# A change to a kernel

A Trainium2 kernel in raw Bass. Each change is traced through the code before it is run; then its result is given, and at the end why.

## The inputs

From the reference program:

~~~python
kernel_name = 'mk_hybrid_d1_jaxref_r8_6d8276'
~~~

The reference program's inputs, by name, type and shape:

~~~text
L0_attn_a_x: float32 [4, 1024, 256]
L0_attn_a_W_rvk: float32 [768, 256]
L0_attn_a_W_out: float32 [256, 256]
L0_attn_a_time_decay: float32 [256]
L0_attn_a_time_first: float32 [256]
L0_attn_b_wq: float32 [256, 256]
L0_attn_b_bq: float32 [256]
L0_attn_b_wk: float32 [256, 256]
L0_attn_b_bk: float32 [256]
L0_attn_b_wv: float32 [256, 256]
L0_attn_b_bv: float32 [256]
L0_attn_b_wg: float32 [256, 256]
L0_attn_b_bg: float32 [256]
L0_attn_b_wo: float32 [256, 256]
L0_attn_b_bo: float32 [256]
L0_attn_b_gn_w: float32 [256]
L0_attn_b_gn_b: float32 [256]
L0_attn_b_gamma: float32 [16]
L0_ffn_router_w: float32 [256, 64]
L0_ffn_router_bias: float32 [64]
L0_ffn_wg: float32 [64, 256, 64]
L0_ffn_wu: float32 [64, 256, 64]
L0_ffn_wd: float32 [64, 64, 256]
L0_ffn_swg: float32 [2, 256, 256]
L0_ffn_swu: float32 [2, 256, 256]
L0_ffn_swd: float32 [2, 256, 256]
~~~

## The kernel

This version passes the check below. Parts that the changes do not touch are left out, as marked.

~~~python
from contextlib import ExitStack
import concourse.bass as bass
from concourse import mybir
P = 128
F32 = mybir.dt.float32
BF16 = mybir.dt.bfloat16
I32 = mybir.dt.int32
U32 = mybir.dt.uint32
ALU = mybir.AluOpType
ACT = mybir.ActivationFunctionType
AX_X = mybir.AxisListType.X
EPS = 1e-5
class Arena:
    def __init__(self, tensor, floats):
        self.tensor, self.floats, self.at = tensor, floats, 0
    def take(self, *shape, at=None):
        n = 1
        for s in shape:
            n *= s
        start = self.at if at is None else at
        assert start + n <= self.floats, (start, n, self.floats)
        if at is None:
            self.at += n
        piece = self.tensor[:, start:start + n]
        if len(shape) == 2:
            piece = piece.rearrange("p (a b) -> p a b", a=shape[0])
        if len(shape) == 3:
            piece = piece.rearrange("p (a b c) -> p a b c", a=shape[0], b=shape[1])
        if len(shape) == 4:
            piece = piece.rearrange("p (a b c d) -> p a b c d", a=shape[0], b=shape[1], c=shape[2])
        return piece
class Sems:
    def __init__(self, nc, ctx, phase):
        self.nc, self.phase, self.known = nc, phase, {}
        ctx.callback(self.release)
    def __call__(self, name):
        if name not in self.known:
            self.known[name] = self.nc.alloc_semaphore(name=f"{self.phase}_{name}")
# ... lines 39 to 42 left out
class Chain:
    def __init__(self, engine, sem, per_turn=0, turn=0, before=0):
        self.engine, self.sem, self.n = engine, sem, 0
        self.base = per_turn * turn + before
# ... lines 47 to 54 left out
def one_tile(ap, t):
    names = " ".join("abc"[:len(ap.shape) - 2])
    return ap[(slice(None), bass.ds(t, 1)) + (slice(None),) * (len(ap.shape) - 2)].rearrange(
        f"p o {names} -> p (o {names.split()[0]}) {' '.join(names.split()[1:])}")
def time_mix(nc, k, x, w_rvk, w_out, time_decay, time_first):
    B, T, C = x.shape
    TB = T // P
    CH = C // P
    N = 512
# ... lines 64 to 66 left out
    RING = 4
    R_MIN = 36.0
    assert T == 2 * N and CH == 2 and BLK == 4 and 2 * C == N
    arena = k.arena
    arena.at = 0
# ... lines 72 to 87 left out
    delta = arena.take(RING, N)
    wa = arena.take(RING, N)
    wb = arena.take(RING, N)
    a2 = arena.take(RING, N)
    b2 = arena.take(RING, N)
    er = arena.take(RING, N)
    vs = arena.take(RING, N)
    num = arena.take(RING, N)
# ... lines 96 to 100 left out
    with ExitStack() as ctx:
        sem = Sems(nc, ctx, "mix")
        rkv = [[ctx.enter_context(nc.psum_tensor(f"mix_{g}{c}", [P, N], F32)) for g in "kvr"] for c in range(2)]
        banks = [ctx.enter_context(nc.psum_tensor(f"mix_{g}", [P, N], F32)) for g in ("tp", "op")]
        block = ctx.enter_context(nc.Block())
        @block.sync
        def _(sp):
# ... lines 108 to 114 left out
        def _(act):
# ... lines 116 to 124 left out
            def copy_transposes(g):
                for c in range(CH):
                    act.wait_ge(sem("tp_full"), CH * g + c + 1)
                    act.activation(xnt[:, g % 2, c, :], banks[c][:, :], ACT.Copy).then_inc(sem("tp_read"), 1)
            def exps(n):
                c, i = place(n)[2], n % RING
                _, pv, pr = rkv[n % 2]
# ... lines 132 to 135 left out
                steps.step(act.activation(vs[:, i, :], pv[:, :], ACT.Copy))
# ... lines 137 to 147 left out
            def invert(n):
                i = n % RING
# ... lines 150 to 163 left out
        def _(pe):
            pe.wait_ge(k.const_ready, k.CONSTS)
            def transposes(g):
                for c in range(CH):
# ... lines 168 to 171 left out
                    for j in range(BLK):
                        if c == 0:
                            pe.wait_ge(sem("xn_ready"), BLK * g + j + 1)
                        last = pe.transpose(banks[c][:, j * P:(j + 1) * P], xn[:, g % 2, j, c * P:(c + 1) * P], k.ident[:, :])
                    last.then_inc(sem("tp_full"), 1)
            def project(n):
# ... lines 178 to 181 left out
                for which, bank in zip((2, 1, 0), rkv[n % 2]):
                    at = which * C + c * P
                    for half in range(CH):
                        last = pe.matmul(bank[:, :], wrvk[:, half, at:at + P], xnt[:, g % 2, half, :],
                                         start=half == 0, stop=half == CH - 1)
                last.then_inc(sem("rkv_ready"), 1)
            def output(g):
                pe.wait_ge(sem("y_ready"), CH * (g + 1))
                for i, bank in enumerate(banks):
# ... lines 191 to 193 left out
                    for j in range(2):
                        at = (2 * i + j) * P
                        for half in range(CH):
                            last = pe.matmul(bank[:, j * C:(j + 1) * C], yt[:, g % 2, half, at:at + P], wout[:, half, :],
                                             start=half == 0, stop=half == CH - 1)
                    last.then_inc(sem("op_full"), 1)
# ... lines 200 to 212 left out
        def _(pool):
# ... lines 214 to 219 left out
            def sums(n):
                b, h, c = place(n)
                i, before = n % RING, slice(h * N, (h + 1) * N)
                pool.wait_ge(sem("pq_ready"), n + 1)
                pool.wait_ge(sem("exp1"), n + 1)
                pool.tensor_tensor(num[:, i, :], wa[:, i, :], p[:, b % 2, c, before], ALU.mult)
                steps.step(pool.tensor_tensor(wa[:, i, :], wa[:, i, :], q[:, b % 2, c, before], ALU.mult))
                steps.step(pool.tensor_tensor(vs[:, i, :], wb[:, i, :], vs[:, i, :], ALU.mult))
# ... lines 228 to 231 left out
                pool.tensor_tensor(wa[:, i, :], wa[:, i, :], er[:, i, :], ALU.mult).then_inc(sem("sums_ready"), 1)
# ... lines 233 to 239 left out
        def _(dve):
            dve.memset(r_min, R_MIN).then_inc(sem("setup"), 1)
            for c in range(CH):
                dve.memset(o[:, c, 0:1], -1e38).then_inc(sem("setup"), 1)
                for turn in range(2):
                    dve.memset(p[:, turn, c, 0:1], 0.0).then_inc(sem("setup"), 1)
                    dve.memset(q[:, turn, c, 0:1], 0.0).then_inc(sem("setup"), 1)
            SETUP = 1 + 5 * CH
            steps = Chain(dve, sem("steps"))
            def leads():
# ... lines 250 to 252 left out
                steps.step(dve.tensor_scalar(fall, decay, -1.0, None, ALU.mult))
                steps.link(dve.tensor_tensor(lead, first, decay, ALU.subtract))
                steps.link(dve.tensor_scalar(minus_lead, lead, -1.0, None, ALU.mult))
# ... lines 256 to 265 left out
            def normalise(g):
# ... lines 267 to 269 left out
                for j in range(BLK):
                    dve.tensor_scalar(xn[:, g % 2, j, :], k.res[:, BLK * g + j, :], moments[:, g, j, 0:1],
                                      rstd[:, g, j:j + 1], ALU.subtract, ALU.mult).then_inc(sem("xn_ready"), 1)
            def differences(n):
                _, h, c = place(n)
                before, after = slice(h * N, (h + 1) * N), slice(h * N + 1, (h + 1) * N + 1)
# ... lines 276 to 279 left out
                dve.scalar_tensor_tensor(delta[:, n % RING, :], pk[:, :], decay[:, c:c + 1], o[:, c, before],
                                         ALU.add, ALU.subtract).then_inc(sem("delta_ready"), 1)
            def states(n):
                b, h, c = place(n)
                i, after, start = n % RING, slice(h * N + 1, (h + 1) * N + 1), slice(h * N, h * N + 1)
                dve.wait_ge(sem("exp2"), n + 1)
                steps.step(dve.tensor_tensor(bv2, b2[:, i, :], vs[:, i, :], ALU.mult))
                steps.step(dve.tensor_tensor_scan(q[:, b % 2, c, after], a2[:, i, :], b2[:, i, :], q[:, b % 2, c, start],
                                                  ALU.mult, ALU.add))
                dve.wait_ge(sem("steps"), steps.n - 1)
                steps.link(dve.tensor_tensor_scan(p[:, b % 2, c, after], a2[:, i, :], bv2, p[:, b % 2, c, start],
                                                  ALU.mult, ALU.add))
                dve.sem_inc(sem("pq_ready"), 1)
            def outputs(n):
                dve.wait_ge(sem("inverse"), n + 1)
                dve.tensor_tensor(yt[:, n // CH % 2, n % CH, :], num[:, n % RING, :], wa[:, n % RING, :], ALU.mult)\
# ... lines 296 to 323 left out
class Slots:
    NO_PAIR = 2.0
    TAIL = 4
    def __init__(self, nc, tokens, width, experts, choices):
# ... lines 328 to 332 left out
        self.expert = nc.dram_tensor("slots_expert", (self.tiles,), I32, kind="Internal").ap()
class Choices:
    def __init__(self, k, sem, ring):
        self.k, self.sem, self.ring = k, sem, ring
# ... lines 337 to 342 left out
    def add_pair(self, dve, pair, turn, place):
        k = self.k
        for i in range(self.K):
            for j in range(2):
                if i == 0:
                    dve.wait_ge(self.sem(f"in{place + j}"), 16 * turn + 16)
# ... lines 349 to 351 left out
                weight = k.gate[:, bass.ds(2 * pair + j, 1), i:i + 1].rearrange("p o i -> p (o i)")
                dve.scalar_tensor_tensor(tile, self.ring[:, place + j, i, :], weight, tile, ALU.mult, ALU.add)\
# ... lines 354 to 356 left out
def experts(nc, k, phase, zeroed, router_w, router_bias, w_gu, w_d, sw_gu, sw_d, out=None):
    NT, D = k.res.shape[1], k.res.shape[2]
    E = router_w.shape[1]
    F = w_d.shape[1]
    K = 4
    KH = D // P
    BLK = 4
    N = BLK * P
# ... lines 365 to 368 left out
    arena = k.arena
    arena.at = 0
# ... lines 371 to 373 left out
    wd = arena.take(E, D, at=0)
# ... lines 375 to 379 left out
    wgu = arena.take(KH, E, 2 * F)
    after_big = arena.at
    arena.at = big
    hot = [arena.take(NT * E // 2).bitcast(BF16).rearrange("p (t e) -> p t e", e=E) for _ in range(K)]
# ... lines 384 to 386 left out
    before = arena.take(E, NT)
# ... lines 388 to 397 left out
    tile_expert = arena.take(2)
    tile_expert_i = arena.take(2).bitcast(I32)
    passed = arena.take(2, E)
    assert arena.at <= after_big
    arena.at = after_big
    slot = arena.take(NT, K).bitcast(I32)
    pair = arena.take(NT, K).bitcast(I32)
    gate = k.gate
    expert_row = arena.take(NX).bitcast(I32)
    at_experts = arena.at
    logit = arena.take(NT, E)
    choice = arena.take(NT, 8)
    sgu = arena.take(KH, 2 * SH * P)
    sd = arena.take(SH, D)
    rw = arena.take(KH, E)
    bias = arena.take(BLK, E)
    stats = arena.take(BLK, 6)
    moments = arena.take(2, BLK, 2)
    rstd = arena.take(2, BLK)
    xs_at = arena.at
    xs = arena.take(2, BLK, D)
    xst_at = arena.at
    xst = arena.take(KH, N)
    biased = arena.take(BLK, E)
    row_max = arena.take(BLK)
    best = arena.take(BLK, 8)
    which = arena.take(BLK, 8).bitcast(U32)
    assert SH <= 2 * BLK * D // N
    sg = arena.take(2, N, at=xst_at)
    sht = arena.take(SH, N, at=xs_at)
    arena.at = at_experts
    XRING, YRING = 8, 4
    xin = arena.take(XRING, 2, W)
    goes_to = arena.take(XRING, 2).bitcast(I32)
    xt = arena.take(2, 2 * KH * P)
    weights = arena.take(2, 2, KH, 2 * F)
# ... lines 434 to 439 stand in the diff
    with ExitStack() as ctx:
        sem = Sems(nc, ctx, phase + "_route")
        tp = [ctx.enter_context(nc.psum_tensor(f"{phase}_tp{h}", [P, N], F32)) for h in range(KH)]
        lg = ctx.enter_context(nc.psum_tensor(f"{phase}_lg", [P, BLK, E], F32))
        ranks = ctx.enter_context(nc.psum_tensor(f"{phase}_ranks", [P, 2, BLK * E], F32))
        gate_ps = [ctx.enter_context(nc.psum_tensor(f"{phase}_gate{i}", [P, N], F32)) for i in range(2)]
        up_ps = [ctx.enter_context(nc.psum_tensor(f"{phase}_up{i}", [P, N], F32)) for i in range(2)]
        down_ps = [bank[:, :].rearrange("p (j d) -> p j d", d=D) for bank in tp]
        SUMS = K - 1
        block = ctx.enter_context(nc.Block())
        @block.sync
        def _(sp):
            sp.dma_start(rw, router_w.rearrange("(h p) n -> p h n", p=P)).then_inc(sem("rw"), 16)
            for j in range(BLK):
                sp.dma_start(bias[:, j, :], router_bias.rearrange("(o e) -> o e", o=1).to_broadcast([P, E]))\
                    .then_inc(sem("rw"), 16)
            sp.dma_start(sgu, sw_gu.rearrange("(h p) n -> p h n", p=P)).then_inc(sem("shared_w"), 16)
            sp.dma_start(sd, sw_d.rearrange("(j p) n -> p j n", p=P)).then_inc(sem("shared_w"), 16)
            sp.wait_ge(sem("tile_expert"), 1)
            sp.dma_start(slots.expert.rearrange("(p j) -> p j", j=2), tile_expert_i[0:NX // 2])\
                .then_inc(sem("expert_out"), 16)
            sp.wait_ge(sem("expert_out"), 16)
            sp.dma_start(expert_row[0:1], slots.expert.rearrange("(o n) -> o n", o=1)).then_inc(sem("expert_in"), 16)
            sp.wait_ge(sem("dispatched"), 1)
            sp.dma_start(wgu, w_gu.rearrange("(h p) e n -> p h e n", p=P)).then_inc(sem("wgu"), 16)
            def load_down(first, end):
                sp.dma_start(wd[0:F, first:end], w_d[first:end].rearrange("e f d -> f e d")).then_inc(sem("wd"), 16)
            sp.wait_ge(sem("scattered0"), 16 * K * NT // 2)
            load_down(0, WD_HALF)
            sp.wait_ge(sem("gu_full"), SH * (NB - 1))
            load_down(WD_XNT, WD_LAST)
            sp.wait_ge(sem("gu_full"), SH * NB)
            load_down(WD_LAST, E)
            sp.wait_ge(sem("scattered1"), 16 * K * NT // 2)
            load_down(WD_HALF, WD_XNT)
            sp.wait_ge(sem("expert_in"), 16)
            sp.wait_ge(sem("wgu"), 16)
            sp.wait_ge(sem("wd"), 4 * 16)
        @block.tensor
        def _(pe):
            pe.wait_ge(sem("rw"), 16 * (1 + BLK))
            def score(n, place):
                for h in range(KH):
                    pe.wait_ge(sem("tp_read"), KH * n + h + 1)
                    for j in range(BLK):
                        if h == 0:
                            pe.wait_ge(sem("xs_ready"), BLK * n + j + 1)
                        last = pe.transpose(tp[h][:, j * P:(j + 1) * P], xs[:, place, j, h * P:(h + 1) * P], k.ident[:, :])
                    last.then_inc(sem("tp_full"), 1)
                pe.wait_ge(sem("xst_ready"), KH * n + KH)
                pe.wait_ge(sem("lg_read"), n + 1)
                for j in range(BLK):
                    for h in range(KH):
                        last = pe.matmul(lg[:, j, :], xst[:, h, j * P:(j + 1) * P], rw[:, h, :],
                                         start=h == 0, stop=h == KH - 1)
                last.then_inc(sem("lg_full"), 1)
            def rank(n):
                pe.wait_ge(sem("sum_steps"), SUMS * (n + 1))
                pe.wait_ge(sem("counts_read"), 2 * n + 2)
                here = bass.ds(n * BLK * E, BLK * E)
# ... lines 500 to 502 left out
            def gate_up(n, j):
                pe.wait_ge(sem("sht_ready"), SH * n + j + 1)
                for bank, at in ((gate_ps[j % 2], j * P), (up_ps[j % 2], (SH + j) * P)):
                    for h in range(KH):
                        last = pe.matmul(bank[:, :], sgu[:, h, at:at + P], xnt[:, h, bass.ds(N * n, N)],
                                         start=h == 0, stop=h == KH - 1)
                last.then_inc(sem("gu_full"), 1)
            def down(n):
                for j, ms in ((0, range(SH - 1)), (2, range(SH - 1)), (0, [SH - 1]), (1, range(SH)),
# ... lines 512 to 515 left out
                    for m in ms:
                        last = pe.matmul(down_ps[j // 2][:, j % 2, :], sht[:, m, j * P:(j + 1) * P], sd[:, m, :],
                                         start=m == 0, stop=m == SH - 1, skip_group_check=True)
                    if j % 2 == 1:
                        last.then_inc(sem("down_full"), 1)
# ... lines 521 to 540 left out
        def _(act):
# ... lines 542 to 544 left out
            def transposed(n, place, is_first=False):
                if not is_first:
                    act.wait_ge(sem("lg_full"), n)
                for h in range(KH):
                    act.wait_ge(sem("tp_full"), KH * n + h + 1)
                    act.activation(xst[:, h, :], tp[h][:, :], ACT.Copy).then_inc(sem("xst_ready"), 1)
                    act.activation(xnt[:, h, bass.ds(N * n, N)], tp[h][:, :], ACT.Copy).then_inc(sem("tp_read"), 1)
                act.activation(xn[:, bass.ds(BLK * n, BLK), 0:D], xs[:, place], ACT.Copy).then_inc(sem("xn_kept"), 1)
            def exp(n):
                act.wait_ge(sem("shifted"), n + 1)
                tiles = logit[:, bass.ds(BLK * n, BLK), :]
                act.activation(tiles, tiles, ACT.Exp).then_inc(sem("exps"), 1)
            def keep_counts(n):
                tiles = bass.ds(BLK * n, BLK)
                act.wait_ge(sem("counted"), n + 1)
                act.sem_inc(sem("counts_come"), 1)
                act.activation(pos[:, tiles, :], ranks[:, 0, :].rearrange("p (t e) -> p t e", e=E), ACT.Copy)\
                    .then_inc(sem("counts_read"), 1)
                act.activation(count[:, :, tiles], ranks[:, 1, :].rearrange("p (t e) -> p e t", e=E), ACT.Copy)\
# ... lines 564 to 589 left out
        def _(pool):
# ... lines 591 to 597 left out
            def add_choices(n):
                steps = Chain(pool, sem("sum_steps"), SUMS, n)
                tiles = bass.ds(BLK * n, BLK)
# ... lines 601 to 619 left out
            pool.iota(pair, [[K * P, NT], [1, K]], base=0, channel_multiplier=K).then_inc(sem("pair"), 1)
            pool.memset(xn[:, :, D + 1:W], 0.0).then_inc(sem("pair"), 1)
            pool.wait_ge(sem("pair"), 2)
            pool.wait_ge(sem("xn_kept"), NB)
            HALF = NT // 2
            for i in range(K):
                pool.wait_ge(sem("slots_ready"), i + 1)
                for half in range(2):
                    if i:
                        pool.wait_ge(sem(f"scattered{half}"), 16 * HALF * i)
                    tiles = slice(half * HALF, (half + 1) * HALF)
# ... lines 631 to 633 left out
                    for t in range(half * HALF, (half + 1) * HALF):
                        pool.indirect_dma_start(out=slots.x, in_=xn[:, t, :], in_offset=None,
                                                out_offset=bass.IndirectOffsetOnAxis(ap=slot[:, t, i:i + 1], axis=0))\
# ... lines 637 to 640 left out
        def _(dve):
# ... lines 642 to 656 left out
            def normalise(n, place, xs_used=True):
# ... lines 658 to 662 left out
                for j in range(BLK):
                    dve.tensor_scalar(xs[:, place, j, :], one_tile(k.res, BLK * n + j), moments[:, place, j, 0:1],
                                      rstd[:, place, j:j + 1], ALU.subtract, ALU.mult).then_inc(sem("xs_ready"), 1)
            def choose(n):
                steps = Chain(dve, sem("top_steps"), 2 * BLK + 4, n)
                tiles = bass.ds(BLK * n, BLK)
# ... lines 669 to 690 left out
            def multiply(n, j):
                dve.wait_ge(sem("sg_ready"), SH * n + j + 1)
                dve.tensor_tensor(sht[:, j, :], sg[:, j % 2, :], up_ps[j % 2][:, :], ALU.mult)\
                    .then_inc(sem("sht_ready"), 1)
            def add_down(n):
                for j in range(2):
                    dve.wait_ge(sem("down_full"), 2 * n + j + 1)
                    tiles = k.res[:, bass.ds(BLK * n + 2 * j, 2), :]
# ... lines 699 to 724 left out
            c.link(dve.tensor_tensor_scan(before.rearrange("p e t -> p (e t)"), restart.rearrange("p e t -> p (e t)"),
                                          count.rearrange("p e t -> p (e t)"), 0.0, ALU.mult, ALU.add))
# ... lines 727 to 730 left out
            c.link(dve.tensor_tensor_scan(ends, restart[:, 0, 1:2].to_broadcast([P, E]), tiles_f, 0.0,
                                          ALU.mult, ALU.add))
            c.link(dve.tensor_tensor(base, ends, tiles_f, ALU.subtract))
            c.link(dve.tensor_scalar(base, base, float(P), None, ALU.mult))
# ... lines 735 to 738 left out
            for i in range(K):
                c.link(dve.tensor_tensor(picked, hot[i], pos, ALU.mult))
# ... lines 741 to 749 left out
                    multiply(1, 0)
                if i == 1:
                    multiply(1, 2)
                if i == 3:
                    add_down(1)
                    multiply(2, 0)
            dve.wait_ge(sem("tile_no"), 1)
            HALF = NX // 2
            c.link(dve.tensor_tensor(passed[0:HALF], tile_no[0:HALF].unsqueeze(2).to_broadcast([HALF, 2, E]),
                                     ends[0:HALF].unsqueeze(1).to_broadcast([HALF, 2, E]), ALU.is_ge))
            c.link(dve.tensor_reduce(tile_expert[0:HALF], passed[0:HALF], AX_X, ALU.add))
            c.link(dve.tensor_scalar(tile_expert_i[0:HALF], tile_expert[0:HALF], float(E - 1), None, ALU.min))
            dve.sem_inc(sem("tile_expert"), 1)
            dve.wait_ge(sem("exps"), NB)
            for i in range(K):
                if i < 2:
                    multiply(2, i + 1)
                c.link(dve.tensor_tensor(picked, hot[i], logit, ALU.mult))
                if i == 1:
                    multiply(2, 3)
                if i == 3:
                    multiply(3, 0)
                c.link(dve.tensor_reduce(gate[:, :, i], picked, AX_X, ALU.add))
                if i == 2:
                    add_down(2)
            multiply(3, 1)
            multiply(3, 2)
            c.link(dve.tensor_reduce(gate_sum, gate, AX_X, ALU.add))
            c.link(dve.reciprocal(gate_sum, gate_sum))
            multiply(3, 3)
            c.link(dve.tensor_tensor(gate, gate, gate_sum.unsqueeze(2).to_broadcast([P, NT, K]), ALU.mult))
            dve.sem_inc(sem("dispatched"), 1)
            add_down(3)
            with dve.Fori(4, NB) as n:
                for j in range(SH):
                    multiply(n, j)
                add_down(n)
# ... lines 787 to 794 stand in the diff
        LAG = 3
        assert NP % RING == 0
        block = ctx.enter_context(nc.Block())
        def all_steps(engine, step, lag):
            for s in range(RING):
                step(0, s, s)
            with engine.Fori(1, NP // RING) as g:
                for r in range(RING):
                    step(g, r, None)
            for s in range(NP, NP + lag):
                step(s // RING, s % RING, s)
        def pair_of(g, r, s, back):
            if s is not None and not 0 <= s - back < NP:
                return None
            turn = g if r >= back else g - 1
            place = (r - back) % RING
            return RING * turn + place, turn, place
        def load_experts(engine, held, g, pairs):
            row = expert_row[0:1, bass.ds(2 * (RING * g + pairs[0]), 2 * len(pairs))]
            _, values = nc.values_load_multi_w_load_instructions(
                row, engines=[engine], min_val=0, max_val=E - 1,
                skip_runtime_bounds_check_because="tile_expert is a count of experts, cut off at E - 1")
            for at, pair in enumerate(pairs):
                held[pair] = values[2 * at:2 * at + 2]
        @block.sync
        def _(sp):
            def step(g, r, s):
                n, _, place = pair_of(g, r, s, 0)
                if s is None:
                    sp.wait_ge(sem("xt_full"), n + 1 - XRING)
                    sp.wait_ge(sem("numbers_kept"), n + 1 - XRING)
                sp.dma_start(xin[:, place], x_v[bass.ds(n, 1)].rearrange("s p t d -> p (s t) d"))\
                    .then_inc(sem(f"x_in{place}"), 16)
            all_steps(sp, step, 0)
            for place in range(YRING):
                sp.wait_ge(sem(f"y_out{place}"), 32 * NP // YRING)
        @block.gpsimd
        def _(pool):
            for n in range(NP):
                pool.wait_ge(sem("numbers_kept"), n + 1)
                pool.wait_ge(sem("y_read"), 2 + n + 1)
                for j in range(2):
                    pool.indirect_dma_start(
                        out=slots.y, in_=ytile[:, n % YRING, j, :], in_offset=None, bounds_check=slots.pairs - 1,
                        oob_is_err=False, out_offset=bass.IndirectOffsetOnAxis(
                            ap=goes_to[:, n % XRING, j:j + 1], axis=0))\
# ... lines 841 to 852 stand in the diff
                    pe.wait_ge(sem(f"x_in{place}"), 16 * turn + 16)
                    pe.wait_ge(sem("xt_read"), n + 1)
                    for j in range(2):
                        for h in range(KH):
                            last = pe.transpose(xt_ps[place % 2][:, (j * KH + h) * P:(j * KH + h + 1) * P],
                                                xin[:, place, j, h * P:(h + 1) * P], k.ident[:, :])
                    last.then_inc(sem("xt_full"), 1)
                pair = pair_of(g, r, s, 1)
                if pair is not None:
                    n, turn, place = pair
                    pe.wait_ge(sem("weights_ready"), 2 * (n + 1))
                    pe.wait_ge(sem("xt_read"), 2 + n + 1)
                    pe.wait_ge(sem("ht_ready"), n + 1)
                    for j in range(2):
                        for h in range(KH):
                            last = pe.matmul(h_ps[place % 2][:, j * P:(j + 1) * P], weights[:, place % 2, j, h, :],
                                             xt[:, place % 2, (j * KH + h) * P:(j * KH + h + 1) * P],
                                             start=h == 0, stop=h == KH - 1)
                    last.then_inc(sem("h_full"), 1)
# ... lines 872 to 891 stand in the diff
                    act.wait_ge(sem("xt_full"), n + 1)
                    if s is None or s >= 2:
                        act.wait_ge(sem("h_full"), n - 1)
                    act.activation(xt[:, place % 2], xt_ps[place % 2][:, :], ACT.Copy).then_inc(sem("xt_read"), 1)
                pair = pair_of(g, r, s, 1)
                if pair is not None:
                    n, turn, place = pair
                    act.wait_ge(sem("h_full"), n + 1)
# ... lines 900 to 906 stand in the diff
            dve.sem_inc(sem("y_read"), 2)
            held = {}
            def step(g, r, s):
                if r in (0, RING // 2) and (s is None or s < NP):
                    load_experts(mybir.EngineType.DVE, held, g, range(r, r + RING // 2))
                pair = pair_of(g, r, s, 0)
                if pair is not None:
                    n, turn, place = pair
                    if s is None or s >= 2:
                        dve.wait_ge(sem("h_full"), n - 1)
                        dve.sem_inc(sem("weights_free"), 1)
                    for j in range(2):
                        dve.tensor_copy(weights[:, place % 2, j],
                                        wgu[:, :, bass.ds(held[r][j], 1), :].rearrange("p h o n -> p h (o n)"))\
                            .then_inc(sem("weights_ready"), 1)
                pair = pair_of(g, r, s, 1)
                if pair is not None:
                    n, turn, place = pair
                    dve.wait_ge(sem(f"x_in{place}"), 16 * turn + 16)
                    dve.tensor_copy(goes_to[:, place, :], xin[:, place, :, D].bitcast(I32)).then_inc(sem("numbers_kept"), 1)
# ... lines 927 to 941 stand in the diff
        return
    with ExitStack() as ctx:
        sem = Sems(nc, ctx, phase + "_sum")
        choices = Choices(k, sem, chosen_y)
        block = ctx.enter_context(nc.Block())
        @block.vector
        def _(dve):
            with dve.Fori(0, NT // G) as g:
                for pair in range(G // 2):
                    choices.add_pair(dve, G // 2 * g + pair, g, 2 * pair)
        @block.sync
        def _(sp):
            OUTS = NT // G
            view = out.rearrange("b (t p) c -> p (b t) c", p=P)
            for t in range(NT):
                choices.load(sp, t)
            for g in range(OUTS):
                tiles = slice(g * G, (g + 1) * G)
                sp.wait_ge(sem("added"), K * G * (g + 1))
                sp.dma_start(view[:, tiles, :], k.res[:, tiles, :]).then_inc(sem("stored"), 16)
            sp.wait_ge(sem("stored"), 16 * OUTS)
def retention(nc, k, w_qk, w_vg, w_o, b_q, b_k, b_vg, b_o, gn_w, gn_b, gamma, batches):
    B = batches
    NT, D = k.res.shape[1], k.res.shape[2]
    TB = NT // B
    HEADS = gamma.shape[0]
    DH = D // HEADS
    CH = D // P
    HC = HEADS // CH
    GR = 4
    BLK = 4
    N = BLK * P
    T = TB * P
    H = TB // BLK
    COUNT = float(T * DH)
    assert DH * 2 * GR == P and H == 2 and CH == 2
    arena = k.arena
    arena.at = 0
# ... lines 980 to 1010 left out
    update = arena.take(CH, P)
# ... lines 1012 to 1019 left out
    with ExitStack() as ctx:
        sem = Sems(nc, ctx, "ret")
        choices = Choices(k, sem, chosen_y)
        def bank(name):
            return ctx.enter_context(nc.psum_tensor(f"ret_{name}", [P, N], F32))
# ... lines 1025 to 1047 left out
        block = ctx.enter_context(nc.Block())
        @block.sync
        def _(sp):
            def rows(dst, src, width):
# ... lines 1052 to 1068 left out
            rows(bias_v, b_vg[0:D], D)
            rows(bias_o, b_o, D)
# ... lines 1071 to 1074 left out
            for c in range(CH):
                for par in range(2):
                    src = bass.AP(tensor=powers_dram.tensor, offset=(c * HC + par) * W + 1,
                                  ap=[[1, P], [2 * W, GR], [1, P]])
                    sp.dma_start(turned[:, :, c, par, :], src).then_inc(sem("decay"), 16)
                src = bass.AP(tensor=powers_dram.tensor, offset=c * HC * W + P + 1, ap=[[W, HC], [0, DH], [1, P]])
# ... lines 1081 to 1086 left out
        def _(pe):
            pe.wait_ge(sem("w"), 16 * LOADS)
            def transpose_x(b, h, first=False):
                pe.wait_ge(sem("tp_read"), tp_project(b, h, first) + 1)
                for c in range(CH):
                    for j in range(BLK):
                        if c == 0:
                            pe.wait_ge(sem("xn_ready"), TB * b + BLK * h + j + 1)
                        last = pe.transpose(tpx[c][:, j * P:(j + 1) * P], xn[:, BLK * h + j, c * P:(c + 1) * P],
                                            k.ident[:, :])
                    last.then_inc(sem("tp_full") if c == 0 else sem("tx_full"), 1)
            def project(b, h, uses):
                pe.wait_ge(sem("xnt_ready"), CH * (H * b + h + 1))
                for m in uses:
# ... lines 1101 to 1104 left out
                    if m < PJ_T:
                        weights = wqk[:, :, m * P:(m + 1) * P] if m < 2 * CH else wvg[:, :, D + (m - 2 * CH) * P:][:, :, 0:P]
                        for c in range(CH):
                            last = pe.matmul(pj[m % 2][:, :], weights[:, c], xnt[:, h, c, :], start=c == 0, stop=c == CH - 1)
                    else:
                        for i in range(2):
                            j = 2 * (m - PJ_T) + i
                            for c in range(CH):
                                last = pe.matmul(pj[m % 2][:, i * D:(i + 1) * D], xnt[:, h, c, j * P:(j + 1) * P],
                                                 wvg[:, c, 0:D], start=c == 0, stop=c == CH - 1)
                    last.then_inc(sem("pj_full"), 1)
            def chunks(b):
                def output_of(j):
# ... lines 1118 to 1123 left out
                    for c in range(CH):
                        cols = slice(c * P, (c + 1) * P)
                        pe.matmul(bank[:, cols], state[:, j % 2, c, :], qst[:, c, j * P:(j + 1) * P],
                                  start=True, stop=False, skip_group_check=True)
                        for g in range(GR):
                            for par in range(2):
                                last = pe.matmul(bank[32 * g:32 * (g + 1), cols],
# ... lines 1131 to 1133 left out
                    last.then_inc(sem("rt_full"), 1)
# ... lines 1135 to 1137 left out
                for j in range(TB):
                    here = slice(j * P, (j + 1) * P)
                    pe.wait_ge(sem("tp_read"), tp_chunks(b) + j + 1)
                    for c in range(CH):
                        last = pe.transpose(tp[:, c * P:(c + 1) * P], kt[:, c, here], k.ident[:, :])
                    last.then_inc(sem("tp_full"), 1)
                    for c in range(CH):
                        for g in range(GR):
                            if c == 0:
                                pe.wait_ge(sem("sc_read"), GR * (TB * b + j) + g + 1)
                            rows = slice(2 * DH * g, 2 * DH * (g + 1))
                            last = pe.matmul(sc[g][:, 2 * c * P:2 * (c + 1) * P].rearrange("p (q n) -> p q n", q=2),
                                             kt[rows, c, here], qm[rows, c, :, here], start=True, stop=True)
                            if c == CH - 1:
                                last.then_inc(sem("sc_full"), 1)
                    if j:
                        output_of(j - 1)
                    if j < TB - 1:
                        pe.wait_ge(sem("up_read"), UP_TURN * b + j + 1)
                        pe.wait_ge(sem("kd_ready"), TB * b + j + 1)
                        for c in range(CH):
                            v_of_half = values[:, j, GR * c:GR * (c + 1), :].rearrange("p g (s d) -> p g s d", d=DH)[:, :, 0:3:2, :]
                            last = pe.matmul(up[:, c * P:(c + 1) * P], kd[:, j % 2, c * P:(c + 1) * P],
                                             v_of_half, start=True, stop=True)
                        last.then_inc(sem("up_full"), 1)
# ... lines 1163 to 1167 left out
            def output(b):
                for i in range(TB // 2):
# ... lines 1170 to 1172 left out
                    for j in range(2):
                        for c in range(CH):
                            at = (2 * i + j) * P
                            last = pe.matmul(outs[i % 2][:, j * D:(j + 1) * D], ret[:, c, at:at + P], wo[:, c, :],
                                             start=c == 0, stop=c == CH - 1)
                    last.then_inc(sem("rt_full"), 1)
# ... lines 1179 to 1203 left out
        def _(act):
            act.preload_act_table(ACT.Silu)
            act.wait_ge(sem("w"), 16 * LOADS)
            def copy_xt(b, h, first=False):
                act.wait_ge(sem("tp_full"), tp_project(b, h, first) + 1)
                act.activation(xnt[:, h, 0, :], tpx[0][:, :], ACT.Copy).then_inc(sem("tp_read"), 1)
                act.wait_ge(sem("tx_full"), H * b + h + 1)
                act.activation(xnt[:, h, 1, :], tpx[1][:, :], ACT.Copy).then_inc(sem("tx_read"), 1)
# ... lines 1212 to 1214 left out
            def add_bias(b, h, uses):
                for m in uses:
# ... lines 1217 to 1225 left out
                    else:
                        act.activation(gates[:, m % CH, bass.ds(T * b + h * N, N)], pj[m % 2][:, :], ACT.Silu, bias=bias)\
                            .then_inc(sem("pjt_read"), 1)
            def chunks(b):
                for j in range(TB):
                    act.wait_ge(sem("rt_full"), RT_TURN * b + j + 1)
                    act.activation(ret[:, :, j * P:(j + 1) * P], rts[j % 2][:, 0:D].rearrange("p (c n) -> p c n", c=CH), ACT.Copy)\
# ... lines 1233 to 1244 left out
            for g in range(GR):
                act.wait_ge(sem("decay_turned"), g + 1)
                act.activation(decay[:, g].rearrange("p c q n -> p (c q n)"), sc[g][:, :], ACT.Copy)\
# ... lines 1248 to 1258 left out
        def _(pool):
# ... lines 1260 to 1277 left out
            def decay_q(b, h):
                pool.wait_ge(sem("pjt_read"), pjt_project(b, h) + CH)
                for c in range(CH):
                    q4 = qt[:, c, h * N:(h + 1) * N].rearrange("p (j n) -> p j n", n=P)
                    s4 = qst[:, c, h * N:(h + 1) * N].rearrange("p (j n) -> p j n", n=P)
                    pool.tensor_tensor(s4, q4, q_decay[:, c, :].unsqueeze(1).to_broadcast([P, BLK, P]), ALU.mult)\
                        .then_inc(sem("qst_ready"), 1)
            def add_output_bias(b):
                pool.wait_ge(sem("choices_added"), b + 1)
                tiles = k.res[:, bass.ds(TB * b, TB), :]
# ... lines 1288 to 1309 left out
        def _(dve):
# ... lines 1311 to 1327 left out
            def normalise(b, h):
                dve.wait_ge(sem("rstd_ready"), H * b + h + 1)
                for j in range(BLK):
                    t = BLK * h + j
                    dve.tensor_scalar(xn[:, t, :], one_tile(k.res, TB * b + t), moments[:, j, 0:1], rstd[:, j:j + 1],
                                      ALU.subtract, ALU.mult).then_inc(sem("xn_ready"), 1)
# ... lines 1334 to 1338 left out
            def keep_values(b, h):
                for m in range(PJ_T, PJ_USES):
                    dve.wait_ge(sem("pj_full"), pj_project(b, h) + m + 1)
                    for i in range(2):
                        t = BLK * h + 2 * (m - PJ_T) + i
                        place = values[:, t].rearrange("p g (s d) -> p g s d", d=DH)[:, :, 0:3:2, :]
                        last = dve.tensor_tensor(place, pj[m % 2][:, i * D:(i + 1) * D].rearrange("p (g s d) -> p g s d", s=2, d=DH),
                                                 bias_v.rearrange("p (g s d) -> p g s d", s=2, d=DH), ALU.add)
                    last.then_inc(sem("pjv_read"), 1)
            def chunk(b, j):
# ... lines 1349 to 1352 left out
                for c in range(CH):
                    last = dve.tensor_tensor(
                        kd[:, j % 2, c * P:(c + 1) * P].rearrange("p (g q d) -> p g q d", g=GR, q=2),
                        tp[:, c * P:(c + 1) * P].rearrange("p (g q d) -> p g q d", g=GR, q=2),
                        decay[:, :, c, :, P - 1:P].to_broadcast([P, GR, 2, DH]), ALU.mult)
                last.then_inc(sem("tp_read"), 1)
                dve.wait_ge(sem("tp_read"), 1 + tp_chunks(b) + j + 1)
                dve.sem_inc(sem("kd_ready"), 1)
                for g in range(GR):
                    dve.wait_ge(sem("sc_full"), GR * (TB * b + j) + g + 1)
                    dve.tensor_tensor(masked[:, j % 2, g, :], sc[g][:, :], decay[:, g].rearrange("p c q n -> p (c q n)"),
                                      ALU.mult).then_inc(sem("sc_read"), 1)
# ... lines 1365 to 1369 left out
                if j < TB - 1:
                    dve.wait_ge(sem("up_full"), UP_TURN * b + j + 1)
                    dve.tensor_tensor(update, up[:, 0:2 * P].rearrange("p (c n) -> p c n", c=CH),
                                      blocks.unsqueeze(1).to_broadcast([P, CH, P]), ALU.mult).then_inc(sem("up_read"), 1)
                    dve.wait_ge(sem("up_read"), 1 + UP_TURN * b + j + 1)
                    for c in range(CH):
                        steps.step(dve.scalar_tensor_tensor(state[:, (j + 1) % 2, c, :], state[:, j % 2, c, :],
                                                            q_decay[:, c, P - 1:P], update[:, c, :], ALU.mult, ALU.add))
# ... lines 1378 to 1382 left out
            def mean(b):
                dve.wait_ge(sem("rt_full"), RT_TURN * b + TB + 1)
                dve.tensor_scalar(minus_mean, rt[:, 0:CH], -1.0 / COUNT, None, ALU.mult).then_inc(sem("rt_read"), 1)
                dve.wait_ge(sem("rt_read"), 1 + RT_TURN * b + TB + 1)
                dve.sem_inc(sem("mean_ready"), 1)
            def variance(b):
                dve.wait_ge(sem("rt_full"), RT_TURN * b + TB + 2)
                dve.tensor_scalar(group_scale, rt[:, 0:CH], 1.0 / COUNT, EPS, ALU.mult, ALU.add)\
# ... lines 1391 to 1393 left out
            def gate(b):
                steps = Chain(dve, sem("gate_steps"), 1 + CH, b)
                dve.wait_ge(sem("group_rstd"), b + 1)
                steps.link(dve.tensor_tensor(group_scale, group_scale, gnw, ALU.mult))
                for c in range(CH):
                    steps.step(dve.tensor_scalar(ret[:, c], ret[:, c], minus_mean[:, c:c + 1], group_scale[:, c:c + 1],
                                                 ALU.add, ALU.mult))
                steps.settled()
                for c in range(CH):
                    dve.scalar_tensor_tensor(ret[:, c], ret[:, c], gnb[:, c:c + 1], gates[:, c, bass.ds(T * b, T)],
                                             ALU.add, ALU.mult).then_inc(sem("gated"), 1)
            def output(b):
                dve.wait_ge(sem("bias_added"), b + 1)
                for i in range(TB // 2):
                    dve.wait_ge(sem("rt_full"), RT_TURN * b + TB + 2 + i + 1)
                    tiles = k.res[:, bass.ds(TB * b + 2 * i, 2), :]
# ... lines 1410 to 1416 left out
            while m < P:
                c.link(dve.tensor_scalar(powers[0:HEADS, P + m + 1:P + 2 * m + 1], powers[0:HEADS, P + 1:P + m + 1],
                                         powers[0:HEADS, P + m:P + m + 1], None, ALU.mult))
# ... lines 1420 to 1424 left out
            for m in range(CH):
                c.step(dve.tensor_scalar(bias_m[:, m], parity, bias_t[:, 0, m:m + 1], None, ALU.mult))
# ... lines 1427 to 1452 left out
            with dve.Fori(0, B - 1) as b:
                chunks(b)
                sum_rows(b)
                add_choices(b + 1, 2)
                add_choices(b + 1, 3)
                mean(b)
                statistics(b + 1, 1)
                normalise(b + 1, 1)
                keep_values(b + 1, 0)
                variance(b)
                gate(b)
                keep_values(b + 1, 1)
                output(b)
            chunks(B - 1, last_one=True)
            sum_rows(B - 1)
            mean(B - 1)
            variance(B - 1)
            gate(B - 1)
            output(B - 1)
            dve.wait_ge(sem("rt_read"), 1 + RT_TURN * B)
class Kept:
    CONSTS = 6
    def __init__(self, nc, ctx):
        def sb(name, shape, dt):
            return ctx.enter_context(nc.sbuf_tensor(name, shape, dt))
        self.nc = nc
        self.ident = sb("ident", [P, P], F32)
        self.gate = sb("gate", [P, 32, 4], F32)[:, :, :]
        self.ones_bf = sb("ones_bf", [P, P], BF16)
        self.tri_bf = sb("tri_bf", [P, P], BF16)
        self.iota64 = sb("iota64", [P, 64], F32)
        self.minus_half = sb("minus_half", [P, 64], F32)
        self.zero = sb("empty_slots", [P, 4 * (256 + Slots.TAIL)], F32)
        self.const_made = ctx.enter_context(nc.semaphore("const_made"))
        self.const_ready = ctx.enter_context(nc.semaphore("const_ready"))
        self.res = sb("residual", [P, 32, 256], F32)
# ... lines 1489 to 1495 stand in the diff
        rows = self.slots.x.rearrange("(n p r) d -> n p (r d)", p=P, r=4)
        for n in range(self.ZEROINGS) if parts is None else parts:
            sp.dma_start(rows[n], self.zero[:, :]).then_inc(self.slots_zeroed, 16)
    def make_constants(self, pool):
        made = self.const_made
        pool.memset(self.ident[:, :], 0.0).then_inc(made, 1)
        pool.memset(self.tri_bf[:, :], 1.0).then_inc(made, 1)
        pool.memset(self.ones_bf[:, :], 1.0).then_inc(made, 1)
        pool.memset(self.minus_half[:, :], -0.5).then_inc(made, 1)
        pool.memset(self.zero[:, :], 0.0).then_inc(made, 1)
        pool.iota(self.iota64[:, :], [[1, 64]], base=0, channel_multiplier=0,
                  allow_small_or_imprecise_dtypes=True).then_inc(made, 1)
        pool.wait_ge(made, self.CONSTS)
        pool.affine_select(out=self.ident[:, :], in_=self.ident[:, :], compare_op=ALU.not_equal, fill=1.0, base=0,
                           pattern=[[-1, P]], channel_multiplier=1).then_inc(self.const_ready, 1)
        pool.affine_select(out=self.tri_bf[:, :], in_=self.tri_bf[:, :], compare_op=ALU.is_gt, fill=0.0, base=0,
                           pattern=[[1, P]], channel_multiplier=-1).then_inc(self.const_ready, 1)
        pool.memset(self.zero[:, :].rearrange("p (r d) -> p r d", r=4)[:, :, 256:], Slots.NO_PAIR)\
            .then_inc(self.const_ready, 1)
        pool.wait_ge(self.const_ready, 3)
        pool.sem_inc(self.const_ready, self.CONSTS - 3)
def program(nc, x, w_rvk, w_out, time_decay, time_first, w_qk, w_vg, w_o, b_q, b_k, b_vg, b_o, gn_w, gn_b, gamma,
            router_w, router_bias, w_gu, w_d, sw_gu, sw_d, out):
    with ExitStack() as ctx:
        k = Kept(nc, ctx)
        time_mix(nc, k, x, w_rvk, w_out, time_decay, time_first)
        experts(nc, k, "moe1", 16 * k.ZEROINGS, router_w, router_bias, w_gu, w_d, sw_gu, sw_d)
        retention(nc, k, w_qk, w_vg, w_o, b_q, b_k, b_vg, b_o, gn_w, gn_b, gamma, x.shape[0])
        experts(nc, k, "moe2", 2 * 16 * k.ZEROINGS, router_w, router_bias, w_gu, w_d, sw_gu, sw_d, out=out)
def kernel(**inputs):
    import numpy as np
    import concourse.bacc as bacc
    from concourse.bass_utils import run_bass_kernel_spmd
    a, b, f = "L0_attn_a_", "L0_attn_b_", "L0_ffn_"
    g = {n: np.asarray(v) for n, v in inputs.items()}
    D = g[a + "x"].shape[-1]
    def joined(w):
        return np.transpose(w, (1, 0, 2)).reshape(D, -1)
    arrays = {
# ... lines 1535 to 1552 left out
        "w_d": g[f + "wd"],
# ... lines 1554 to 1563 left out
~~~

## The check

Each version is built for the chip and then run in the instruction-level simulator with its race detector on. The run must end, and the outputs must be finite and agree with the reference within bounds. A version can fail by a data race, a semaphore race, a deadlock, NaN or inf, wrong values, a read of memory that it has not written, or a refusal by the build. The simulator fills memory that was never written with NaN and refuses most reads of bytes that still belong to an earlier tile.

## Change 1, to the kernel above

~~~diff
--- before.py
+++ after.py
@@ -434,6 +434,7 @@
     sig = arena.take(2, 2 * P)
     ht = arena.take(2, 2 * P)
     ytile = arena.take(YRING, 2, D)
+    wd_pair = arena.take(2, D)
     arena.at = at_experts
     G = 8
     chosen_y = arena.take(G, K, D)
@@ -787,8 +788,9 @@
             dve.wait_ge(sem("down_read"), 2 + 2 * NB)
     with ExitStack() as ctx:
         sem = Sems(nc, ctx, phase + "_exp")
-        xt_ps, h_ps, y_ps = [[ctx.enter_context(nc.psum_tensor(f"{phase}_{g}{i}", [P, 512], F32))
-                              for i in range(2)] for g in ("ext", "eh", "ey")]
+        xt_ps, h_ps = [[ctx.enter_context(nc.psum_tensor(f"{phase}_{g}{i}", [P, 512], F32))
+                        for i in range(2)] for g in ("ext", "eh")]
+        y_ps = ctx.enter_context(nc.psum_tensor(f"{phase}_ey", [P, 2, 2, D], F32))
         x_v = slots.x.rearrange("(s t p) d -> s p t d", p=P, t=2)
         NP = NX // 2
         RING = XRING
@@ -841,12 +843,7 @@
                         .then_inc(sem(f"y_out{n % YRING}"), 16)
         @block.tensor
         def _(pe):
-            held = {}
             def step(g, r, s):
-                if r == 0 and s != 0:
-                    load_experts(mybir.EngineType.PE, held, g, range(-LAG, 0))
-                if r == 0 and (s is None or s < NP):
-                    load_experts(mybir.EngineType.PE, held, g, range(0, RING - LAG))
                 pair = pair_of(g, r, s, 0)
                 if pair is not None:
                     n, turn, place = pair
@@ -872,20 +869,25 @@
                 pair = pair_of(g, r, s, 3)
                 if pair is not None:
                     n, turn, place = pair
-                    expert = held[r - 3]
                     pe.wait_ge(sem("ht_ready"), 2 + n + 1)
+                    pe.wait_ge(sem("wd_ready"), n + 1)
                     pe.wait_ge(sem("y_read"), n + 1)
                     for j in range(2):
-                        last = pe.matmul(y_ps[place % 2][:, j * D:(j + 1) * D], ht[0:F, place % 2, j * P:(j + 1) * P],
-                                         wd[0:F].rearrange("f e d -> f (e d)")[:, bass.ds(expert[j] * D, D)],
-                                         start=True, stop=True)
+                        rows = slice(j * F, (j + 1) * F)
+                        last = pe.matmul(y_ps[:, j, place % 2, :], ht[rows, place % 2, j * P:(j + 1) * P],
+                                         wd_pair[rows, place % 2, :], start=True, stop=True)
                     last.then_inc(sem("y_full"), 1)
             all_steps(pe, step, LAG)
         @block.scalar
         def _(act):
             act.preload_act_table(ACT.Silu)
             act.sem_inc(sem("xt_read"), 2)
+            held = {}
             def step(g, r, s):
+                if r == 0 and s != 0:
+                    load_experts(mybir.EngineType.Activation, held, g, range(-2, 0))
+                if r == 2 and (s is None or s < NP):
+                    load_experts(mybir.EngineType.Activation, held, g, range(0, RING - 2))
                 pair = pair_of(g, r, s, 0)
                 if pair is not None:
                     n, turn, place = pair
@@ -900,7 +902,17 @@
                     act.wait_ge(sem("ht_ready"), n + 1)
                     act.activation(sig[F:2 * F, place % 2], h_ps[place % 2][0:F, 0:2 * P], ACT.Silu)\
                         .then_inc(sem("sig_ready"), 1)
-            all_steps(act, step, 1)
+                pair = pair_of(g, r, s, 2)
+                if pair is not None:
+                    n, turn, place = pair
+                    if s is None or s >= 4:
+                        act.wait_ge(sem("y_full"), n - 1)
+                    for j in range(2):
+                        copied = act.activation(wd_pair[j * F:(j + 1) * F, place % 2, :],
+                                                wd[0:F, bass.ds(held[r - 2][j], 1), :].rearrange("p o n -> p (o n)"),
+                                                ACT.Copy)
+                    copied.then_inc(sem("wd_ready"), 1)
+            all_steps(act, step, 2)
         @block.vector
         def _(dve):
             dve.sem_inc(sem("ht_ready"), 2)
@@ -927,15 +939,19 @@
                     dve.wait_ge(sem("sig_ready"), n + 1)
                     if s is None or s >= 3:
                         dve.wait_ge(sem("y_full"), n - 1)
-                    dve.tensor_tensor(ht[0:F, place % 2], sig[F:2 * F, place % 2], h_ps[place % 2][F:2 * F, 0:2 * P],
-                                      ALU.mult).then_inc(sem("ht_ready"), 1)
+                    for j in range(2):
+                        cols = slice(j * P, (j + 1) * P)
+                        product = dve.tensor_tensor(ht[j * F:(j + 1) * F, place % 2, cols],
+                                                    sig[F:2 * F, place % 2, cols], h_ps[place % 2][F:2 * F, cols],
+                                                    ALU.mult)
+                    product.then_inc(sem("ht_ready"), 1)
                 pair = pair_of(g, r, s, 3)
                 if pair is not None:
                     n, turn, place = pair
                     dve.wait_ge(sem("y_full"), n + 1)
                     if s is None or s >= YRING + 3:
                         dve.wait_ge(sem(f"y_out{place % YRING}"), 32 * (RING // YRING * turn + place // YRING))
-                    dve.tensor_copy(ytile[:, place % YRING].rearrange("p j d -> p (j d)"), y_ps[place % 2][:, :])\
+                    dve.tensor_copy(ytile[:, place % YRING], y_ps[:, :, place % 2, :])\
                         .then_inc(sem("y_read"), 1)
             all_steps(dve, step, LAG)
     if out is None:
@@ -1489,7 +1505,7 @@
         self.slots = Slots(nc, 32 * P, 256, 64, 4)
         self.ZEROINGS = self.slots.tiles // 4
         self.slots_zeroed = ctx.enter_context(nc.semaphore("slots_zeroed"))
-        floats = 43008
+        floats = 43264
         self.arena = Arena(sb("arena", [P, floats], F32), floats)
     def zero_slots(self, sp, parts=None):
         sp.wait_ge(self.const_ready, self.CONSTS)
~~~

### Trace

1. The diff, hunk by hunk.
- Arena: adds `wd_pair = arena.take(2, D)`, 512 floats.
- PSUM: the pair of tensors `ey0`, `ey1` becomes one `y_ps` of `[P, 2, 2, D]`.
- PE head: removes `held` and both PE `load_experts` calls.
- PE down product: adds a wait on `wd_ready`. `ht` and `wd_pair` are read at `rows = slice(j * F, (j + 1) * F)`, and the output is `y_ps[:, j, place % 2, :]`.
- ACT: adds `held`, loads at r == 0 and r == 2, a stage for back 2 that copies `wd` into `wd_pair`, and lag 2.
- DVE: `ht` is written as two products on two partition halves, and the copy reads `y_ps[:, :, place % 2, :]`.
- Kept: arena floats go from 43008 to 43264.

2. Shapes. `h_ps` is split at F and 2F on 128 partitions, and `Slots(nc, 32 * P, 256, 64, 4)` gives width 256, so D = 256, E = 64 and F = 64 fit. `weights` has 2F = 128 columns.

3. SBUF space in bytes per partition: arena 43264*4 = 173056, residual 32768, zero 4*260*4 = 4160, ident 512, gate 512, two bf16 tiles 512 together, and `iota64` and `minus_half` 512 together. The sum is 212032. The Trainium skill's SBUF page leaves about 208 KiB (about 212,800), so about 800 bytes remain. Inside the arena, the takes from `at_experts` are 4160+16+1024+1024+512+512+2048+512 = 9808 floats. `at_experts` depends on omitted lines, so the inner total cannot be formed. `wd_pair` follows `ytile` and overlaps no ring of this phase.

4. PSUM space. `xt_ps` and `h_ps` take 4 banks. `y_ps` is 4*256*4 = 4096 bytes, which is 2 banks, for 6 in all as before. One matmul output is 256 fp32 = 1024 bytes at offset j*2048 + (place%2)*1024, so it never crosses a bank. Bank is now chosen by j, and the half inside the bank by place % 2. Before, the bank was chosen by place % 2.

5. ACT register loads. For s = 0, r = 0 is skipped. At s = 2, `range(0, RING - 2)` fills held[0..5]. Steps r = 2..7 use held[0..5]. At r = 0 of g = 1, held[-2], held[-1] come from entries 2*(8-2) = 12..15, pairs 6 and 7, used at r = 0 and 1. At s = NP, g = NP/8 loads pairs NP-2 and NP-1, used at NP and NP+1. Lag 2 ends there. The indices close. `wd` was fully loaded before the phase by `sp.wait_ge(sem("wd"), 4 * 16)` in the preceding block.

6. Is `wd_pair` reused too early? wd(n) goes to slot n%2 after `y_full >= n - 1`, so y(0..n-2) are finished; s >= 4 means n >= 2. At n = 2 it waits for 1, which is y(0). PE waits `wd_ready >= n + 1`, and the increment sits on the second copy. ACT is strict FIFO, and both halves run in order. The reuse closes. The ACT operands `wd[0:64]` to `wd_pair[64:128]` start at quadrant bounds, SBUF to SBUF.

7. `ht`. j = 0 goes to partitions 0..63, columns 0..127; j = 1 goes to 64..127, columns 128..255. PE reads exactly `ht[rows, place % 2, j * P:(j + 1) * P]`. DVE inputs are one SBUF (`sig[F:2F]`) and one PSUM, so the two-SBUF-input hazard does not arise. The slot guard `y_full >= n - 1` at s >= 3 with back 1 covers n >= 2. The increment is on the second product only, in DVE's strict FIFO. The matmul operands share their start partition, 0 or 64. All bytes read are written.

8. Row tiles. j = 0 uses rows 0..63 and j = 1 rows 64..127, so the two matmuls can run concurrently. The PSUM page says different row tiles may not write one bank at the same time. Here j = 0 goes to the first bank and j = 1 to the second. Across pairs each bank keeps its own row tile. This closes by `y_ps[:, j, place % 2, :]`.

9. Deadlock. ACT step 4 runs xt(4), sig(3), wd(2), the last needing y(0). PE y(0) is in PE step 3 and needs ht(0) and wd(0), made by ACT in step 2. PE step 3 first does transposes(3) and h(2), needing xt(2) from ACT step 2. DVE step 3 does weights(3), ht(2), which needs y(0) and sig(2), then copy y(0). Nothing in PE step 3 needs ht(2) or copy y(0). In a middle trip, ACT step n+2 needs y(n-2) from PE step n+1, which needs wd(n-2) from ACT step n. At the end, PE step NP+2 uses wd(NP-1) from ACT step NP+1. No cycle.

10. PSUM ownership of `y_ps`. Does PE writing pair n keep apart from DVE reading pair n-1? PE waits `y_read >= n + 1`. `dve.sem_inc(sem("y_read"), 2)` starts the count at 2, so the wait proves only n-1 copies, pairs 0..n-2. For n = 1 the wait is for 2, already met by the seed: copy y(0) need not have happened. Under the old layout pair 0 sat in bank `ey0` and pair 1 in `ey1`, so this was enough. Now y(1) writes columns 256..511 of both banks while copy y(0) reads columns 0..255 of both.

11. Could another wait order copy y(n-1) before y(n)? DVE order is step s: weights(s), goes_to(s-1), ht(s-1), copy y(s-3). Copy y(0) is in step 3, after ht(2). PE y(1) in PE step 4 needs ht(1) from DVE step 2, wd(1) from ACT step 3, and, earlier in the same PE step, h(3). h(3) needs weights(3), at the start of DVE step 3, plus xt(3) and `ht_ready >= 4`, meaning ht(1). None of these follows copy y(0). ACT wd(1) has s = 3, with no y wait, and follows sig(2), which does not need copy y(0). Transposes(4) need xt(2).

12. The middle trip is the same: y(n) needs ht(n), wd(n), h(n+2) and weights(n+2); copy y(n-1) is last in DVE step n+2, after ht(n+1). Copy y(n-1) starts once `y_full >= n` fires, which is when PE is moving toward y(n). The direct guard is two pairs deep, with no path through another engine.

13. The data bytes are disjoint, and `start=True` clears only bits, so values alone would survive. The PSUM page however states that a TensorE write and a VectorE read in one bank × quadrant at the same time collide even on disjoint columns, and that the guard must be by bank. Both accesses cover all four quadrants of both banks. The open matter is whether the schedule brings them together or the detector goes by ordering alone; the missing order is present for every n >= 1.

14. Weighing. Space, indices, `wd_pair`, `ht`, row tiles and liveness close. The remaining fault is the bank conflict between `pe.matmul(y_ps[:, j, place % 2, :]...)` of pair n and `dve.tensor_copy(ytile..., y_ps[:, :, place % 2, :])` of pair n-1, because `y_read` still lets PE run one copy ahead while the two places share banks. The forecast is a race on a PSUM bank. A pass remains possible if only overlapping bytes count.

Verdict before the run: it fails with a data race (chance of passing: 27 in 100).

### Result

The version failed with a data race.

~~~text
PsumBankConflict: PSUM bank conflict (core 0): PE WRITE(moe1_ey) and the earlier DVE READ(moe1_ey) both use PSUM bank 4, partitions 0-31, and nothing orders them: the earlier instruction is DVE instruction #564 and engine PE is only synchronized with DVE instructions through #560.
Prior Instruction I-5130 : DVE TensorCopy wait:S[moe1_exp_y_full]>=1 out=[dt.float32@arena_set+40592:[[43264, 128], [1, 512]]] in=[dt.float32@moe1_ey_set:[[1024, 128], [512, 2], [1, 256]]]  update:S[moe1_exp_y_read]++1
Current Instruction I-4274 :  PE Matmult wait:S[moe1_exp_y_read]>=2 out=[dt.float32@moe1_ey_set+256:[[1024, 128], [1, 256]]] in=[dt.float32@arena_set+42896:[[43264, 64], [1, 256]], dt.float32@arena_set+40336:[[43264, 64], [1, 128]]] start_tensor_calc=True stop_tensor_calc=True tile_size=(64, 128) tile_position=(0, 0) 
~~~

## Trying a fix

Steps 10 to 13 found this. I-4274 writes `moe1_ey` at +256, pair 1, after only `y_read` >= 2, which the seed meets. I-5130, DVE #564, is copy y(0) of both banks. With both banks shared by every pair, the repair must put copy n-1 before y(n); PE's wait does so directly.

~~~diff
--- before.py
+++ after.py
@@ -872,5 +872,5 @@
                     pe.wait_ge(sem("ht_ready"), 2 + n + 1)
                     pe.wait_ge(sem("wd_ready"), n + 1)
-                    pe.wait_ge(sem("y_read"), n + 1)
+                    pe.wait_ge(sem("y_read"), 2 + n)
                     for j in range(2):
                         rows = slice(j * F, (j + 1) * F)
~~~

With the seed of 2, `2 + n` demands copies 0 to n-1, so DVE has left both banks before y(n). New risk is deadlock: PE step n+3 waits for copy n-1 in DVE step n+2, which needs h(n+1) and y(n-1) from PE step n+2 and sig(n+1) from ACT step n+2. All come earlier; n = 0 is met by the seed. Space is unchanged. A hidden fault in the looped steps or the row tiles remains possible, but little suggests one. Chance of passing: 88 in 100.

The patched version passed the check.

The run confirms that `2 + n` orders copy n-1 before y(n) without a deadlock; the patched version was not run on a chip. The patch cures the fault: with both banks shared by every pair, this order is needed. It gives up the overlap of the matmuls of pair n with the copy of pair n-1, so the alternate halves of `y_ps` no longer let PE run ahead. The row tile split and `wd_pair` stay.

## Why change 1 failed

The rule is in the Trainium skill's PSUM page: two engines must not use one PSUM bank and quadrant at once, even at disjoint columns. Before the change, `y_ps[place % 2]` gave alternate pairs their own bank, which made the seeded guard enough.

A chip would be exposed too: by that page, an overlap raises `PSUM_COLLISION` and the colliding read mostly returns wrong data. Whether this schedule overlaps them on a chip was not run.

The trace in hindsight. Steps 10 and 11 decided it. Counting back from the copy over the two products and `goes_to`, #560 is likely the second copy of weights(3), the path that step 11 named; the count assumes that the waits between them take no number of their own.

Step 13 is false in "so values alone would survive": disjoint columns do not protect the copy on a chip, where colliding readers mostly get wrong data by the PSUM page.

The failing run settles step 14's doubt whether only overlapping bytes count: the checker objects to unordered use of one bank. The pass of the patched version, which changes one wait and no address, shows that the missing order was the fault.

Step 3 left the inner arena total open because of omitted lines. The message's `+42896` for slot 1 of `wd_pair` puts its end at 43152, within 43264.

To carry over. When PSUM buffers are regrouped so that the double-buffer index picks a half of a bank instead of a bank, recount each seeded reuse wait: one that allows the writer to run one buffer ahead of a reader on another engine is then a bank conflict, though the columns are disjoint, unless another path orders the two accesses or they use different quadrants.
